# A change to a kernel

A Trainium2 kernel in raw Bass. Each change is traced through the code before it is run; then its result is given, and at the end why.

## The inputs

The reference program's inputs, by name, type and shape:

~~~text
x: float32 [32, 128, 512]
ctx_2048: float32 [32, 128, 512]
L0_attn_Wq: float32 [512, 512]
L0_attn_Wk: float32 [512, 512]
L0_attn_Wv: float32 [512, 512]
L0_attn_Wo: float32 [512, 512]
L0_xattn_gamma: float32 []
L0_ffn_w1: float32 [2048, 512]
L0_ffn_b1: float32 [2048]
L0_ffn_ln_g: float32 [2048]
L0_ffn_ln_b: float32 [2048]
L0_ffn_w2: float32 [512, 2048]
L0_ffn_b2: float32 [512]
~~~

## The kernel

This version passes the check below. Parts that the changes do not touch are left out, as marked.

~~~python
from contextlib import ExitStack
import concourse.bass as bass
import numpy as np
from concourse import mybir
F32 = mybir.dt.float32
F32R = mybir.dt.float32r
BF16 = mybir.dt.bfloat16
ALU = mybir.AluOpType
ACT = mybir.ActivationFunctionType
AX = mybir.AxisListType
P = 128
S = 128
D = 512
KC = D // P
NH = 16
DH = D // NH
HPC = P // DH
XH = 8
XD = S // XH
F = 2048
FC = F // P
EPS = 1e-5
MASKED = -1e30
PARTS = 3
X_PARTS = ((0, 3), (48, 2), (80, 1))
C_PARTS = (0, 0, 0, 1, 1, 2)
STACK = XD * len(C_PARTS)
ROWS = STACK + PARTS
# ... lines 29 to 41 stand in the diff
        wo_lo = sb("wo_lo", [P, KC, D], F32R)
        ident = sb("ident", [P, P])
        ident_b = sb("ident_b", [P, P], BF16)
        mask4 = sb("mask4", [P, HPC, P], BF16)
        cos = sb("cos", [P, DH])
        sin = sb("sin", [P, DH])
        xT = sb("xT", [P, D])
        xT_hi = sb("xT_hi", [P, KC, P], F32R)
        xT_lo = sb("xT_lo", [P, KC, P], F32R)
# ... lines 51 to 53 left out
        q_rot = sb("q_rot", [P, D])
        k_sin = sb("k_sin", [P, D])
        k_cos = sb("k_cos", [P, D])
        k_rot = sb("k_rot", [P, D])
        v1 = sb("v1", [P, NH, DH + 1])
        qT = sb("qT", [P, KC, P])
        kT = sb("kT", [P, KC, HPC, P])
        smax = sb("smax", [P, NH])
        prob = sb("prob", [P, NH, P])
        probT = sb("probT", [P, NH, P])
        rden = sb("rden", [P, NH])
# ... lines 65 to 67 left out
        x1_sum = sb("x1_sum", [P, D])
        bn = sb("bn", [P, 6])
        mv = sb("mv", [P, 2])
        vare = sb("vare", [P, 1])
        neg_half = sb("neg_half", [P, 1])
        rstd = sb("rstd", [P, 1])
        x1 = sb("x1", [P, D])
        x1_part = sb("x1_part", [P, PARTS, D], BF16)
        x1_rest = sb("x1_rest", [P, D])
        c_in = sb("c_in", [P, D])
        c_part = sb("c_part", [P, PARTS, D], BF16)
        c_rest = sb("c_rest", [P, D])
        bank = [ctx.enter_context(nc.psum_tensor(f"a_bank{i}", [P, D], F32)) for i in range(8)]
        v_ps, q_ps, k_ps, o_ps = bank[4], bank[5], bank[6], bank[7]
        w_ld = sem("w_ld")
        const_ld = sem("const_ld")
        w_hi_done = sem("w_hi_done")
        w_lo_done = sem("w_lo_done")
        pool_const = sem("pool_const")
        xT_ld = sem("xT_ld")
        x_ld = sem("x_ld")
        c_ld = sem("c_ld")
# ... lines 90 to 95 stand in the diff
        v_done = sem("v_done")
        q_rope = sem("q_rope")
        k_rope = sem("k_rope")
        tr_done = sem("tr_done")
        trT_done = sem("trT_done")
        score_done = sem("score_done")
        smax_done = sem("smax_done")
        sub_done = sem("sub_done")
        exp_done = sem("exp_done")
        pT_done = sem("pT_done")
        pT_act = sem("pT_act")
        pT_dve = sem("pT_dve")
        av_done = sem("av_done")
        rden_done = sem("rden_done")
        o_done = sem("o_done")
        oT_done = sem("oT_done")
        oT_hi_done = sem("oT_hi_done")
# ... lines 113 to 174 stand in the diff
        @block.gpsimd
        def _(pool):
            pool.memset(neg_half[:, :], -0.5).then_inc(pool_const, 1)
            def copy(out, in_):
                pool.sem_inc(pool_passed, 1)
# ... lines 180 to 186 stand in the diff
                pool.tensor_tensor(xT_lo[:, :, :], xT[:, :].rearrange("p (c n) -> p c n", c=KC),
# ... lines 188 to 195 stand in the diff
                for e in range(2):
                    pool.tensor_tensor(s3[:, :, e:DH:2], q3[:, :, 1 - e:DH:2],
                                       sin[:, e:DH:2].unsqueeze(1).broadcast_to([P, NH, DH // 2]),
                                       ALU.mult).then_inc(q_rope, 1)
                pool.tensor_tensor(r3, q3, cos[:, :].unsqueeze(1).broadcast_to([P, NH, DH]),
                                   ALU.mult).then_inc(q_rope, 1)
                pool.wait_ge(q_rope, 4 * b + 3)
                pool.tensor_tensor(q_rot[:, :], q_rot[:, :], q_sin[:, :], ALU.add).then_inc(q_rope, 1)
            def split3(src, part, rest, s, b):
                copy(part[:, 0, :], src).then_inc(s, 1)
                pool.wait_ge(s, 4 * b + 1)
                pool.tensor_tensor(rest, src, part[:, 0, :], ALU.subtract).then_inc(s, 1)
                pool.wait_ge(s, 4 * b + 2)
                copy(part[:, 1, :], rest).then_inc(s, 1)
# ... lines 210 to 219 stand in the diff
                pool.tensor_scalar(x1[:, :], x1_sum[:, :], mv[:, 0:1], rstd[:, 0:1], ALU.subtract,
                                   ALU.mult).then_inc(x1_done, 1)
                pool.wait_ge(x1_done, b + 1)
# ... lines 223 to 315 stand in the diff
            dve.memset(v1[:, :, :].rearrange("p h d -> p (h d)"), 1.0).then_inc(rden_done, 1)
            for n in range(4):
# ... lines 318 to 328 stand in the diff
                for e in range(2):
                    dve.tensor_tensor(s3[:, :, e:DH:2], k3[:, :, 1 - e:DH:2],
                                      sin[:, e:DH:2].unsqueeze(1).broadcast_to([P, NH, DH // 2]),
                                      ALU.mult).then_inc(k_rope, 1)
                dve.tensor_tensor(c3, k3, cos[:, :].unsqueeze(1).broadcast_to([P, NH, DH]),
                                  ALU.mult).then_inc(k_rope, 1)
                dve.wait_ge(k_rope, 4 * b + 4)
                dve.tensor_tensor(k_rot[:, :], k_cos[:, :], k_sin[:, :], ALU.add).then_inc(k_rope, 1)
            def out_low(b):
# ... lines 338 to 399 stand in the diff
                n = 0
                for a, b in ((a_hi, b_hi), (a_hi, b_lo), (a_lo, b_hi)):
                    for c in range(KC):
# ... lines 403 to 483 stand in the diff
    with ExitStack() as ctx:
        def sb(name, shape, dt=F32):
            return ctx.enter_context(nc.sbuf_tensor("b_" + name, shape, dt))
        def sem(name):
            return ctx.enter_context(nc.semaphore("b_" + name))
        xs = [[sb(f"xs{p}{g}", [ROWS, XG, D], BF16) for g in range(2)] for p in range(2)]
        cs = [[sb(f"cs{p}{g}", [ROWS, XG, D], BF16) for g in range(2)] for p in range(2)]
        ident = sb("ident", [P, P])
        cT_in = sb("cT_in", [P, KC, S])
        vT = [sb(f"vT{p}", [P, KC, XH, 2 * XD]) for p in range(2)]
        prob = [sb(f"prob{i}", [P, D]) for i in range(8)]
        smax = [sb(f"smax{g}", [P, XG * KC]) for g in range(2)]
# ... lines 496 to 501 left out
        rden = sb("rden", [P, XH * D // P])
# ... lines 503 to 506 left out
        const_ld = sem("const_ld")
# ... lines 508 to 511 left out
        score_done = sem("score_done")
        exp_done = sem("exp_done")
# ... lines 514 to 518 left out
        av_done = sem("av_done")
# ... lines 520 to 522 left out
        rden_done = sem("rden_done")
# ... lines 524 to 609 left out
            def values(s, p, first=False):
                b = 2 * s + p
                pool.wait_ge(cT_ld, 16 * b + 16)
                if not first:
                    pool.wait_ge(av_done, XH * (b - 1))
                pool.sem_inc(pool_passed, 1)
                pool.tensor_scalar(vT[p][:, :, :, 0:XD], cT_in[:, :, :].rearrange("p c (h d) -> p c h d", h=XH),
                                   1.0, 0.0, ALU.mult, ALU.add).then_inc(vT_done, 1)
# ... lines 618 to 625 left out
            def step(s, p, first, last):
                store_max(s, p, 1)
                if not last:
                    values(*after(s, p), first=first)
                    store_max(*after(s, p), 0)
# ... lines 631 to 641 left out
            def step(t, first, second=False):
                for n in range(XH):
                    for j in range(XG):
                        u = XG * n + j
                        act.wait_ge(score_done, UNITS * t + u + 1)
                        if j == 0 and not (first and n < 2):
                            act.wait_ge(av_done, XH * t + n - 1)
                        act.activation(prob[u % 8][:, :], e_ps[u % 2][:, :], ACT.Exp, scale=0.25).then_inc(
                            exp_done, 1)
                    if n == 1 and not first:
                        copy_heads(t - 1, 1, first=second)
                    if n == 5:
                        copy_heads(t, 0, first=first)
# ... lines 655 to 696 left out
            def step(s, p, first, second, last):
                t = 2 * s + p
                for n in range(XH):
                    if not last:
                        for j in range(XG):
                            unit_max(t + 1, XG * n + j)
                    if n == 0:
                        split_max(s, p, 1, first=first)
                    if n == 4 and not last:
                        split_max(*after(s, p), 0)
                    if n == 5 and not first:
                        reciprocals(t - 1, first=second)
# ... lines 709 to 777 left out
def feed_forward(nc, NB, t_in, scratch, stage, w_ld, out):
    N1 = F // D
    with ExitStack() as ctx:
        def sb(name, shape, dt=F32):
            return ctx.enter_context(nc.sbuf_tensor("c_" + name, shape, dt))
        def sem(name):
            return ctx.enter_context(nc.semaphore("c_" + name))
# ... lines 785 to 791 left out
        ident_b = sb("ident_b", [P, P], BF16)
# ... lines 793 to 799 left out
        rden = sb("rden", [P, D])
        x1 = sb("x1", [P, D])
# ... lines 802 to 852 left out
        const_ld = sem("const_ld")
# ... lines 854 to 901 left out
        out_st = sem("out_st")
        pool_passed = sem("pool_passed")
# ... lines 904 to 920 stand in the diff
                         (b1[:, :], t_in["b1"].partition_broadcast(P)),
                         (ln_g[:, :], t_in["ln_g"].partition_broadcast(P)),
                         (ln_b[:, :], t_in["ln_b"].partition_broadcast(P)),
                         (b2[:, :], t_in["b2"].partition_broadcast(P))):
                sp.dma_start(c, d).then_inc(const_ld, 16)
            def step(t, on):
                if on(0):
                    if later(t):
                        sp.wait_ge(x2_sum_done, t)
                    src = scratch["heads"][bass.ds(t * (2 * P), 2 * P), :].rearrange(
                        "(h r) q -> h r q", r=2 * XD)[:, 0:XD, :]
                    sp.dma_start(head[:, :], src).then_inc(up_ld, 16)
                    src = scratch["rden"][bass.ds(t * XH, XH), :].unsqueeze(1).broadcast_to([XH, XD, D])
                    sp.dma_start(rden[:, :], src).then_inc(up_ld, 16)
                    sp.dma_start(x1[:, :], rows(scratch["x1"], t)).then_inc(up_ld, 16)
                if on(1):
                    sp.wait_ge(x2_done, t)
                    sp.dma_start(rows(scratch["x2"], t - 1), x2[:, :]).then_inc(x2_st, 16)
                if on(5):
                    b = t - 5
                    sp.wait_ge(x2_st, 16 * b + 16)
                    if later(b):
                        sp.wait_ge(y_sum_done, b)
                    sp.dma_start(x2_again[:, :], rows(scratch["x2"], b)).then_inc(x2_again_ld, 16)
# ... lines 945 to 951 stand in the diff
        def _(pool):
            pool.memset(neg_half[:, :], -0.5).then_inc(pool_const, 1)
            pool.memset(magic[:, :], ROUND).then_inc(pool_const, 1)
            def clip(m):
                for c in range(KC):
                    part = stage[m][:, c * F:(c + 1) * F]
                    pool.wait_ge(w_scaled, KC * m + c + 1)
                    pool.tensor_scalar(part, part, ROUND - 1.0, ROUND + 1.0, ALU.max, ALU.min).then_inc(w_clipped, 1)
            def x2_norm(b):
# ... lines 961 to 970 left out
                pool.tensor_scalar(x2[:, :], x2_sum[:, :], up_mv[:, 0:1], up_rstd[:, 0:1], ALU.subtract,
                                   ALU.mult).then_inc(x2_done, 1)
# ... lines 973 to 1005 left out
            def gain(b):
                pool.wait_ge(norm_done, b + 1)
                pool.tensor_tensor(h_norm[:, :], h_norm[:, :], ln_g[:, :], ALU.mult).then_inc(gain_done, 1)
# ... lines 1009 to 1021 left out
                if on(2):
                    gain(t - 2)
            pool.wait_ge(pool_const, 2)
# ... lines 1025 to 1031 stand in the diff
            act.wait_ge(w_ld, 32)
            for c in range(KC):
                if c:
                    act.wait_ge(w_abs_done, c)
                act.activation(h_square[:, :], stage[1][:, c * F:(c + 1) * F], ACT.Abs,
                               accum_out=w_abs[:, 1, c:c + 1]).then_inc(w_abs_done, 1)
            def scale(m):
                act.wait_ge(w_red, 3 * m + 7)
                for c in range(KC):
                    part = stage[m][:, c * F:(c + 1) * F]
                    act.activation(part, part, ACT.Identity, bias=magic[:, 0:1],
                                   scale=w_scale[:, m:m + 1]).then_inc(w_scaled, 1)
# ... lines 1044 to 1056 left out
            def normalise(b):
                act.wait_ge(mid_bias_done, b + 1)
                if later(b):
                    act.wait_ge(h_ln_done, b)
                act.activation(h_norm[:, :], h_act[:, :], ACT.Identity, bias=mid_bias[:, 0:1],
                               scale=mid_rstd[:, 0:1]).then_inc(norm_done, 1)
# ... lines 1063 to 1082 left out
            def hq_transposed(b):
                for g in range(2):
# ... lines 1085 to 1087 left out
                    act.activation(hqT[:, 8 * g:8 * g + 8, :], hqT_ps[g][:, :].rearrange("p (c n) -> p c n", c=8),
                                   ACT.Copy).then_inc(hqT_done, 1)
            def step(t, on):
# ... lines 1091 to 1094 left out
                if on(2):
                    normalise(t - 2)
# ... lines 1097 to 1102 left out
                if on(0):
                    xq_transposed(t)
                if on(3):
# ... lines 1106 to 1112 stand in the diff
            for c in range(KC):
                dve.tensor_reduce(w_abs[:, 0, c:c + 1], stage[0][:, c * F:(c + 1) * F], AX.X, ALU.add,
                                  apply_absolute_value=True).then_inc(w_red, 1)
            def mean(m):
# ... lines 1117 to 1119 left out
                dve.tensor_reduce(w_sum[:, m:m + 1], w_abs[:, m, :], AX.X, ALU.add).then_inc(w_red, 1)
                dve.wait_ge(w_tot, m + 1)
                dve.tensor_scalar(w_mean[:, m:m + 1], y_ps[:, m:m + 1], 1.0 / (D * F), EPS, ALU.mult,
                                  ALU.max).then_inc(w_red, 1)
                dve.wait_ge(w_red, 3 * m + 6)
                dve.reciprocal(w_scale[:, m:m + 1], w_mean[:, m:m + 1]).then_inc(w_red, 1)
            def unshift(m):
                dst = (w1 if m == 0 else w2)[:, :, :].rearrange("p a b -> p (a b)")
                for c in range(KC):
                    dve.wait_ge(w_clipped, KC * m + c + 1)
                    dve.tensor_scalar(dst[:, c * F:(c + 1) * F], stage[m][:, c * F:(c + 1) * F], -ROUND, None,
                                      ALU.add).then_inc(w_done, 1)
# ... lines 1132 to 1202 left out
            def residual(b):
                dve.wait_ge(y_done, b + 1)
                dve.wait_ge(x2_again_ld, 16 * b + 16)
                if later(b):
                    dve.wait_ge(result_done, b)
                dve.tensor_tensor(y_sum[:, :], y[:, :], x2_again[:, :], ALU.add).then_inc(y_sum_done, 1)
# ... lines 1209 to 1233 left out
            def step(t, on):
# ... lines 1235 to 1267 left out
                if on(5):
                    residual(t - 5)
# ... lines 1270 to 1276 left out
                    quantise_h(t - 4)
            mean(0)
# ... lines 1279 to 1285 stand in the diff
            for m in range(2):
                pe.wait_ge(w_red, 3 * m + 5)
                pe.matmul(y_ps[:, m:m + 1], ones[:, :], w_sum[:, m:m + 1], start=True, stop=True).then_inc(w_tot, 1)
            def transpose_h(b, g):
                pe.wait_ge(hq_done, b + 1)
                if later(b):
                    pe.wait_ge(hqT_done, 2 * b - 1 + g)
                for c in range(8):
                    at = (8 * g + c) * P
                    last = pe.transpose(hqT_ps[g][:, c * P:(c + 1) * P], hq[:, at:at + P], ident_b[:, :])
# ... lines 1296 to 1323 left out
            def step(t, on):
                if on(3):
                    transpose_h(t - 3, 0)
                if on(0):
                    transpose_x2(t)
                if on(3):
                    transpose_h(t - 3, 1)
                if on(0):
# ... lines 1332 to 1338 stand in the diff
    x1 = dram("scratch_x1", [NB * P, D])
    x2 = dram("scratch_x2", [NB * P, D])
    x_part = dram("scratch_x_part", [NB * PARTS * P, D], BF16)
    c_part = dram("scratch_c_part", [NB * PARTS * P, D], BF16)
    heads = dram("scratch_heads", [NB * 2 * P, D])
    rden = dram("scratch_rden", [NB * XH, D])
    per_part = rden.rearrange("r (c q) -> (r c) q", q=XH * D // P)
    self_attention(nc, NB, t_in, {"x1": x1, "x_part": x_part, "c_part": c_part})
    with ExitStack() as ctx:
        stage = [ctx.enter_context(nc.sbuf_tensor(f"stage{m}", [P, KC * F], F32)) for m in range(2)]
        w_ld = ctx.enter_context(nc.semaphore("w_ld"))
# ... lines 1350 to 1366 left out
def kernel(**inputs):
# ... lines 1368 to 1370 left out
    x, ctx = a["x"], a["ctx_2048"]
    NB = x.shape[0]
# ... lines 1373 to 1387 left out
    t_in = {k[3:]: nc.dram_tensor(k, v.shape, mybir.dt.from_np(v.dtype), kind="ExternalInput").ap()
            for k, v in arrays.items()}
    for k in ("ident_b", "mask"):
        t_in[k] = t_in[k].bitcast(BF16)
# ... lines 1392 to 1395 left out
~~~

## The check

Each version is built for the chip and then run in the instruction-level simulator with its race detector on. The run must end, and the outputs must be finite and agree with the reference within bounds. A version can fail by a data race, a semaphore race, a deadlock, NaN or inf, wrong values, a read of memory that it has not written, or a refusal by the build. The simulator fills memory that was never written with NaN and refuses most reads of bytes that still belong to an earlier tile.

## Change 1, to the kernel above

~~~diff
--- before.py
+++ after.py
@@ -29,13 +29,24 @@
 ROUND = 12582912.0
 def rows(ap, b, n=P):
     return ap[bass.ds(b * n, n), :]
+def later(b):
+    return not (isinstance(b, int) and b == 0)
+def pipeline(eng, NB, depth, step, weights=None):
+    for t in range(depth + 1):
+        step(t, lambda k: k <= t)
+        if weights and t == 1:
+            weights()
+    with eng.Fori(depth + 1, NB) as t:
+        step(t, lambda k: True)
+    for t in range(NB, NB + depth):
+        step(t, lambda k: t - k < NB)
 def self_attention(nc, NB, t_in, scratch):
     with ExitStack() as ctx:
         def sb(name, shape, dt=F32):
             return ctx.enter_context(nc.sbuf_tensor("a_" + name, shape, dt))
         def sem(name):
             return ctx.enter_context(nc.semaphore("a_" + name))
-        stage = sb("stage", [P, KC, D])
+        stage = [sb(f"stage{n}", [P, KC, D]) for n in range(4)]
         w_hi = sb("w_hi", [P, KC, 3 * D], F32R)
         w_lo = sb("w_lo", [P, KC, 3 * D], F32R)
         wo_hi = sb("wo_hi", [P, KC, D], F32R)
@@ -90,6 +101,7 @@
         x1_st = sem("x1_st")
         part_st = sem("part_st")
         cpart_st = sem("cpart_st")
+        xT_hi_done = sem("xT_hi_done")
         xT_split = sem("xT_split")
         proj_done = sem("proj_done")
         q_raw_done = sem("q_raw_done")
@@ -113,62 +125,66 @@
         oT_lo_done = sem("oT_lo_done")
         out_done = sem("out_done")
         sum_done = sem("sum_done")
-        bn_done = sem("bn_done")
-        mv_done = sem("mv_done")
-        vare_done = sem("vare_done")
+        stat_done = sem("stat_done")
         rstd_done = sem("rstd_done")
         x1_done = sem("x1_done")
         x1_split = sem("x1_split")
         c_split = sem("c_split")
-        xT_hi_done = sem("xT_hi_done")
         pool_passed = sem("pool_passed")
         dve_passed = sem("dve_passed")
+        CONSTS = 4 + HPC
         block = ctx.enter_context(nc.Block())
         @block.sync
         def _(sp):
+            def load_weight(n, w):
+                sp.dma_start(stage[n][:, :, :], t_in[w]).then_inc(w_ld, 16)
+            def step(t, on):
+                if on(0):
+                    if later(t):
+                        sp.wait_ge(xT_split, t)
+                    sp.dma_start(xT[:, :], rows(t_in["xT"], t)).then_inc(xT_ld, 16)
+                if on(1):
+                    b = t - 1
+                    if later(b):
+                        sp.wait_ge(sum_done, b)
+                    sp.dma_start(x[:, :], rows(t_in["x"], b)).then_inc(x_ld, 16)
+                if on(3):
+                    b = t - 3
+                    sp.wait_ge(x1_done, b + 1)
+                    sp.dma_start(rows(scratch["x1"], b), x1[:, :]).then_inc(x1_st, 16)
+                    sp.wait_ge(x1_split, 4 * b + 4)
+                    for j in range(PARTS):
+                        dst = scratch["x_part"][bass.ds(b * PARTS * P + j * P, P), :]
+                        sp.dma_start(dst.rearrange("(d h) q -> h d q", h=XH), x1_part[:, j, :]).then_inc(
+                            part_st, 16)
+                if on(2):
+                    b = t - 2
+                    sp.wait_ge(c_split, 4 * b + 4)
+                    for j in range(PARTS):
+                        dst = scratch["c_part"][bass.ds(b * PARTS * P + j * P, P), :]
+                        sp.dma_start(dst.rearrange("(d h) q -> h d q", h=XH), c_part[:, j, :]).then_inc(
+                            cpart_st, 16)
+                if on(1):
+                    b = t - 1
+                    if later(b):
+                        sp.wait_ge(c_split, 4 * b)
+                    sp.dma_start(c_in[:, :], rows(t_in["ctx"], b)).then_inc(c_ld, 16)
+            load_weight(0, "wqT")
+            step(0, lambda k: k == 0)
             for c, d in ((ident[:, :], t_in["ident"]), (ident_b[:, :], t_in["ident_b"]), (cos[:, :], t_in["cos"]),
                          (sin[:, :], t_in["sin"])):
                 sp.dma_start(c, d).then_inc(const_ld, 16)
             for h in range(HPC):
                 sp.dma_start(mask4[:, h, :], t_in["mask"]).then_inc(const_ld, 16)
-            for n, w in enumerate((t_in["wqT"], t_in["wkT"], t_in["wvT"], t_in["woT"])):
-                if n:
-                    sp.wait_ge(w_lo_done, n)
-                sp.dma_start(stage[:, :, :], w).then_inc(w_ld, 16)
-                if n < 2:
-                    if n:
-                        sp.wait_ge(xT_split, n)
-                    sp.dma_start(xT[:, :], rows(t_in["xT"], n)).then_inc(xT_ld, 16)
-            sp.dma_start(c_in[:, :], rows(t_in["ctx"], 0)).then_inc(c_ld, 16)
-            def stores(b):
-                sp.wait_ge(x1_done, b + 1)
-                sp.dma_start(rows(scratch["x1"], b), x1[:, :]).then_inc(x1_st, 16)
-                sp.wait_ge(x1_split, 4 * b + 4)
-                for j in range(PARTS):
-                    dst = scratch["x_part"][bass.ds(b * PARTS * P + j * P, P), :]
-                    sp.dma_start(dst.rearrange("(d h) q -> h d q", h=XH), x1_part[:, j, :]).then_inc(part_st, 16)
-            def step(t, ahead=2):
-                first = isinstance(t, int) and t == 0
-                if not first:
-                    sp.wait_ge(sum_done, t)
-                sp.dma_start(x[:, :], rows(t_in["x"], t)).then_inc(x_ld, 16)
-                if ahead > 1:
-                    sp.wait_ge(xT_split, t + 2)
-                    sp.dma_start(xT[:, :], rows(t_in["xT"], t + 2)).then_inc(xT_ld, 16)
-                if not first:
-                    stores(t - 1)
-                sp.wait_ge(c_split, 4 * t + 4)
-                for j in range(PARTS):
-                    dst = scratch["c_part"][bass.ds(t * PARTS * P + j * P, P), :]
-                    sp.dma_start(dst.rearrange("(d h) q -> h d q", h=XH), c_part[:, j, :]).then_inc(cpart_st, 16)
-                if ahead > 0:
-                    sp.dma_start(c_in[:, :], rows(t_in["ctx"], t + 1)).then_inc(c_ld, 16)
-            step(0)
-            with sp.Fori(1, NB - 2) as t:
-                step(t)
-            step(NB - 2, ahead=1)
-            step(NB - 1, ahead=0)
-            stores(NB - 1)
+            load_weight(1, "wkT")
+            load_weight(2, "wvT")
+            load_weight(3, "woT")
+            for t in range(1, 4):
+                step(t, lambda k: k <= t)
+            with sp.Fori(4, NB) as t:
+                step(t, lambda k: True)
+            for t in range(NB, NB + 3):
+                step(t, lambda k: t - k < NB)
             sp.wait_ge(x1_st, 16 * NB)
             sp.wait_ge(part_st, 16 * PARTS * NB)
             sp.wait_ge(cpart_st, 16 * PARTS * NB)
@@ -180,7 +196,7 @@
                 return pool.tensor_scalar(out, in_, 1.0, 0.0, ALU.mult, ALU.add)
             def split_xT(b):
                 pool.wait_ge(xT_ld, 16 * b + 16)
-                if not (isinstance(b, int) and b == 0):
+                if later(b):
                     pool.wait_ge(proj_done, 3 * b)
                 copy(xT_hi[:, :, :], xT[:, :].rearrange("p (c n) -> p c n", c=KC)).then_inc(xT_hi_done, 1)
                 pool.wait_ge(xT_hi_done, b + 1)
@@ -188,8 +204,8 @@
                                    xT_hi[:, :, :].bitcast(F32), ALU.subtract).then_inc(xT_split, 1)
             def rope_q(b):
                 pool.wait_ge(q_raw_done, b + 1)
-                if not (isinstance(b, int) and b == 0):
-                    pool.wait_ge(tr_done, 2 * b - 1)
+                if later(b):
+                    pool.wait_ge(tr_done, 2 * b)
                 q3 = q_raw[:, :].rearrange("p (h d) -> p h d", h=NH)
                 s3 = q_sin[:, :].rearrange("p (h d) -> p h d", h=NH)
                 r3 = q_rot[:, :].rearrange("p (h d) -> p h d", h=NH)
@@ -210,10 +226,12 @@
                 pool.wait_ge(s, 4 * b + 3)
                 pool.tensor_tensor(part[:, 2, :], rest, part[:, 1, :], ALU.subtract).then_inc(s, 1)
             def norm_x1(b):
-                pool.wait_ge(vare_done, b + 1)
+                pool.wait_ge(stat_done, 3 * b + 3)
+                if later(b):
+                    pool.wait_ge(x1_done, b)
                 pool.tensor_tensor(rstd[:, :], vare[:, :], neg_half[:, :], ALU.pow).then_inc(rstd_done, 1)
                 pool.wait_ge(rstd_done, b + 1)
-                if not (isinstance(b, int) and b == 0):
+                if later(b):
                     pool.wait_ge(x1_st, 16 * b)
                     pool.wait_ge(part_st, 16 * PARTS * b)
                 pool.sem_inc(pool_passed, 1)
@@ -223,93 +241,88 @@
                 split3(x1[:, :], x1_part, x1_rest[:, :], x1_split, b)
             def split_ctx(b):
                 pool.wait_ge(c_ld, 16 * b + 16)
-                if not (isinstance(b, int) and b == 0):
+                if later(b):
                     pool.wait_ge(cpart_st, 16 * PARTS * b)
                 split3(c_in[:, :], c_part, c_rest[:, :], c_split, b)
+            def step(t, on):
+                if on(2):
+                    split_ctx(t - 2)
+                if on(0):
+                    split_xT(t)
+                    rope_q(t)
+                if on(2):
+                    norm_x1(t - 2)
             pool.wait_ge(pool_const, 1)
-            pool.wait_ge(const_ld, 16 * (4 + HPC))
-            split_xT(0)
-            rope_q(0)
-            split_xT(1)
-            rope_q(1)
-            split_xT(2)
-            split_ctx(0)
-            def step(t, rope=True, xT_too=True):
-                norm_x1(t - 1)
-                if rope:
-                    rope_q(t + 1)
-                if xT_too:
-                    split_xT(t + 2)
-                split_ctx(t)
-            with pool.Fori(1, NB - 2) as t:
-                step(t)
-            step(NB - 2, xT_too=False)
-            step(NB - 1, rope=False, xT_too=False)
-            norm_x1(NB - 1)
+            pool.wait_ge(const_ld, 16 * CONSTS)
+            pipeline(pool, NB, 2, step)
         @block.scalar
         def _(act):
             for n in range(4):
                 act.wait_ge(w_ld, 16 * n + 16)
                 dst = w_hi[:, :, n * D:(n + 1) * D] if n < 3 else wo_hi[:, :, :]
-                act.activation(dst, stage[:, :, :], ACT.Copy).then_inc(w_hi_done, 1)
+                act.activation(dst, stage[n][:, :, :], ACT.Copy).then_inc(w_hi_done, 1)
             def query(b):
                 act.wait_ge(proj_done, 3 * b + 1)
-                if not (isinstance(b, int) and b == 0):
+                if later(b):
                     act.wait_ge(q_rope, 4 * b)
                 act.activation(q_raw[:, :], q_ps[:, :], ACT.Copy).then_inc(q_raw_done, 1)
             def values(b):
                 act.wait_ge(proj_done, 3 * b + 3)
-                if not (isinstance(b, int) and b == 0):
+                if later(b):
                     act.wait_ge(av_done, 2 * b)
                 else:
                     act.wait_ge(rden_done, 1)
                 act.activation(v1[:, :, 0:DH], v_ps[:, :].rearrange("p (h d) -> p h d", h=NH),
                                ACT.Copy).then_inc(v_done, 1)
-            def transposed(t):
-                act.wait_ge(tr_done, 2 * t + 1)
-                act.activation(qT[:, :, :], q_ps[:, :].rearrange("p (c n) -> p c n", c=KC),
-                               ACT.Copy).then_inc(trT_done, 1)
-                act.wait_ge(tr_done, 2 * t + 2)
+            def k_transposed(b):
+                act.wait_ge(tr_done, 2 * b + 1)
+                if later(b):
+                    act.wait_ge(score_done, 4 * b)
                 for j in range(HPC):
                     lo, hi = DH * j, DH * (j + 1)
                     last = act.activation(kT[lo:hi, :, j, :],
                                           k_ps[lo:hi, :].rearrange("p (c n) -> p c n", c=KC), ACT.Copy)
                 last.then_inc(trT_done, 1)
-            def probabilities(t):
-                for g in range(2):
-                    act.wait_ge(sub_done, 4 * t + 2 * g + 2)
-                    act.activation(prob[:, 8 * g:8 * g + 8, :], prob[:, 8 * g:8 * g + 8, :], ACT.Exp,
-                                   scale=float(1.0 / np.sqrt(np.float32(DH)))).then_inc(exp_done, 1)
-            def prob_transposed(t):
-                for g in range(2):
-                    act.wait_ge(pT_done, 4 * t + g + 1)
-                    if g == 0 and not (isinstance(t, int) and t == 0):
-                        act.wait_ge(av_done, 2 * t)
-                    act.activation(probT[:, 4 * g:4 * g + 4, :], bank[g][:, :].rearrange("p (h n) -> p h n", h=4),
-                                   ACT.Copy).then_inc(pT_act, 1)
+            def q_transposed(b):
+                act.wait_ge(tr_done, 2 * b + 2)
+                act.activation(qT[:, :, :], q_ps[:, :].rearrange("p (c n) -> p c n", c=KC),
+                               ACT.Copy).then_inc(trT_done, 1)
+            def exponentials(b, g):
+                act.wait_ge(sub_done, 4 * b + 2 * g + 2)
+                act.activation(prob[:, 8 * g:8 * g + 8, :], prob[:, 8 * g:8 * g + 8, :], ACT.Exp,
+                               scale=float(1.0 / np.sqrt(np.float32(DH)))).then_inc(exp_done, 1)
+            def prob_transposed(b, g):
+                act.wait_ge(pT_done, 4 * b + g + 1)
+                if g == 0 and later(b):
+                    act.wait_ge(av_done, 2 * b)
+                act.activation(probT[:, 4 * g:4 * g + 4, :], bank[g][:, :].rearrange("p (h n) -> p h n", h=4),
+                               ACT.Copy).then_inc(pT_act, 1)
             def out_high(b):
                 act.wait_ge(oT_done, b + 1)
-                if not (isinstance(b, int) and b == 0):
+                if later(b):
                     act.wait_ge(out_done, b)
                 act.activation(oT_hi[:, :, :], o_ps[:, :].rearrange("p (c n) -> p c n", c=KC),
                                ACT.Copy).then_inc(oT_hi_done, 1)
-            query(0)
-            values(0)
-            def step(t, before=True, after=True):
-                if before:
+            def step(t, on):
+                if on(0):
+                    query(t)
+                if on(1):
+                    exponentials(t - 1, 1)
+                if on(0):
+                    k_transposed(t)
+                if on(1):
+                    prob_transposed(t - 1, 0)
+                if on(0):
+                    q_transposed(t)
+                if on(1):
+                    prob_transposed(t - 1, 1)
+                if on(0):
+                    values(t)
+                if on(1):
                     out_high(t - 1)
-                transposed(t)
-                probabilities(t)
-                if after:
-                    query(t + 1)
-                prob_transposed(t)
-                if after:
-                    values(t + 1)
-            step(0, before=False)
-            with act.Fori(1, NB - 1) as t:
-                step(t)
-            step(NB - 1, after=False)
-            out_high(NB - 1)
+                if on(0):
+                    exponentials(t, 0)
+            pipeline(act, NB, 1, step)
         @block.vector
         def _(dve):
             dve.memset(kT[:, :, :, :].rearrange("p c j n -> p (c j n)"), 0.0).then_inc(k_rope, 1)
@@ -318,11 +331,11 @@
                 dve.wait_ge(w_hi_done, n + 1)
                 hi, lo = ((w_hi[:, :, n * D:(n + 1) * D], w_lo[:, :, n * D:(n + 1) * D]) if n < 3
                           else (wo_hi[:, :, :], wo_lo[:, :, :]))
-                dve.tensor_tensor(lo, stage[:, :, :], hi.bitcast(F32), ALU.subtract).then_inc(w_lo_done, 1)
+                dve.tensor_tensor(lo, stage[n][:, :, :], hi.bitcast(F32), ALU.subtract).then_inc(w_lo_done, 1)
             def rope_k(b):
                 dve.wait_ge(proj_done, 3 * b + 2)
-                if not (isinstance(b, int) and b == 0):
-                    dve.wait_ge(tr_done, 2 * b)
+                if later(b):
+                    dve.wait_ge(tr_done, 2 * b - 1)
                 k3 = k_ps[:, :].rearrange("p (h d) -> p h d", h=NH)
                 s3 = k_sin[:, :].rearrange("p (h d) -> p h d", h=NH)
                 c3 = k_cos[:, :].rearrange("p (h d) -> p h d", h=NH)
@@ -338,62 +351,75 @@
                 dve.wait_ge(oT_hi_done, b + 1)
                 dve.tensor_tensor(oT_lo[:, :, :], o_ps[:, :].rearrange("p (c n) -> p c n", c=KC),
                                   oT_hi[:, :, :].bitcast(F32), ALU.subtract).then_inc(oT_lo_done, 1)
-            def shifted(t):
-                for g in range(4):
-                    s3 = bank[g][:, :].rearrange("p (h n) -> p h n", h=4)
-                    dve.wait_ge(score_done, 4 * t + g + 1)
-                    dve.tensor_reduce(smax[:, 4 * g:4 * g + 4], s3, AX.X, ALU.max).then_inc(smax_done, 1)
-                    dve.wait_ge(smax_done, 4 * t + g + 1)
-                    if g == 0 and not (isinstance(t, int) and t == 0):
-                        dve.wait_ge(pT_done, 4 * t)
-                    dve.tensor_tensor(prob[:, 4 * g:4 * g + 4, :], s3,
-                                      smax[:, 4 * g:4 * g + 4].unsqueeze(2).broadcast_to([P, 4, P]),
-                                      ALU.subtract).then_inc(sub_done, 1)
+            def maxima(b, g):
+                dve.wait_ge(score_done, 4 * b + g + 1)
+                dve.tensor_reduce(smax[:, 4 * g:4 * g + 4], bank[g][:, :].rearrange("p (h n) -> p h n", h=4), AX.X,
+                                  ALU.max).then_inc(smax_done, 1)
+            def shift(b, g):
+                dve.wait_ge(smax_done, 4 * b + g + 1)
+                if later(b):
+                    dve.wait_ge(pT_done, 4 * b - 3 + g)
+                dve.tensor_tensor(prob[:, 4 * g:4 * g + 4, :], bank[g][:, :].rearrange("p (h n) -> p h n", h=4),
+                                  smax[:, 4 * g:4 * g + 4].unsqueeze(2).broadcast_to([P, 4, P]),
+                                  ALU.subtract).then_inc(sub_done, 1)
             def residual(b):
                 dve.wait_ge(out_done, b + 1)
                 dve.wait_ge(x_ld, 16 * b + 16)
-                if not (isinstance(b, int) and b == 0):
+                if later(b):
                     dve.wait_ge(x1_done, b)
                 dve.tensor_tensor(x1_sum[:, :], v_ps[:, :], x[:, :], ALU.add).then_inc(sum_done, 1)
+            def statistics(b):
                 dve.wait_ge(sum_done, b + 1)
-                dve.bn_stats(bn[:, :], x1_sum[:, :]).then_inc(bn_done, 1)
-                dve.wait_ge(bn_done, b + 1)
+                dve.bn_stats(bn[:, :], x1_sum[:, :]).then_inc(stat_done, 1)
+                dve.wait_ge(stat_done, 3 * b + 1)
                 dve.sem_inc(dve_passed, 1)
-                dve.bn_aggr(mv[:, :], bn[:, :]).then_inc(mv_done, 1)
-                dve.wait_ge(mv_done, b + 1)
-                dve.tensor_scalar(vare[:, :], mv[:, 1:2], EPS, None, ALU.add).then_inc(vare_done, 1)
-            def prob_transposed(t):
-                for g in range(2, 4):
-                    dve.wait_ge(pT_done, 4 * t + g + 1)
-                    dve.tensor_copy(probT[:, 4 * g:4 * g + 4, :],
-                                    bank[g][:, :].rearrange("p (h n) -> p h n", h=4)).then_inc(pT_dve, 1)
-            def normalise(t):
-                for g, av in enumerate((o_ps, bank[0])):
-                    a3 = av[:, 0:8 * (DH + 1)].rearrange("p (h d) -> p h d", h=8)
-                    dve.wait_ge(av_done, 2 * t + g + 1)
-                    dve.reciprocal(rden[:, 8 * g:8 * g + 8], a3[:, :, DH]).then_inc(rden_done, 1)
-                    dve.wait_ge(rden_done, 2 * t + g + 2)
-                    dve.tensor_tensor(o[:, 8 * g:8 * g + 8, :], a3[:, :, 0:DH],
-                                      rden[:, 8 * g:8 * g + 8].unsqueeze(2).broadcast_to([P, 8, DH]),
-                                      ALU.mult).then_inc(o_done, 1)
-            dve.wait_ge(const_ld, 16 * (4 + HPC))
-            rope_k(0)
-            def step(t, before=True, after=True):
-                if before:
+                dve.bn_aggr(mv[:, :], bn[:, :]).then_inc(stat_done, 1)
+                dve.wait_ge(stat_done, 3 * b + 2)
+                dve.tensor_scalar(vare[:, :], mv[:, 1:2], EPS, None, ALU.add).then_inc(stat_done, 1)
+            def prob_transposed(b, g):
+                dve.wait_ge(pT_done, 4 * b + g + 1)
+                if g == 2 and later(b):
+                    dve.wait_ge(av_done, 2 * b - 1)
+                dve.tensor_copy(probT[:, 4 * g:4 * g + 4, :],
+                                bank[g][:, :].rearrange("p (h n) -> p h n", h=4)).then_inc(pT_dve, 1)
+            def normalise(b, g):
+                av = (o_ps, bank[0])[g]
+                a3 = av[:, 0:8 * (DH + 1)].rearrange("p (h d) -> p h d", h=8)
+                dve.wait_ge(av_done, 2 * b + 2 - g)
+                dve.reciprocal(rden[:, 8 * g:8 * g + 8], a3[:, :, DH]).then_inc(rden_done, 1)
+                dve.wait_ge(rden_done, 2 * b + 3 - g)
+                if later(b):
+                    dve.wait_ge(oT_done, b)
+                dve.tensor_tensor(o[:, 8 * g:8 * g + 8, :], a3[:, :, 0:DH],
+                                  rden[:, 8 * g:8 * g + 8].unsqueeze(2).broadcast_to([P, 8, DH]),
+                                  ALU.mult).then_inc(o_done, 1)
+            def step(t, on):
+                if on(0):
+                    rope_k(t)
+                if on(1):
+                    prob_transposed(t - 1, 2)
+                    prob_transposed(t - 1, 3)
+                    normalise(t - 1, 1)
+                    normalise(t - 1, 0)
+                if on(0):
+                    maxima(t, 0)
+                    shift(t, 0)
+                if on(1):
                     out_low(t - 1)
-                shifted(t)
-                if before:
+                if on(0):
+                    maxima(t, 1)
+                    maxima(t, 2)
+                    shift(t, 1)
+                    shift(t, 2)
+                if on(1):
                     residual(t - 1)
-                if after:
-                    rope_k(t + 1)
-                prob_transposed(t)
-                normalise(t)
-            step(0, before=False)
-            with dve.Fori(1, NB - 1) as t:
-                step(t)
-            step(NB - 1, after=False)
-            out_low(NB - 1)
-            residual(NB - 1)
+                if on(0):
+                    maxima(t, 3)
+                    shift(t, 3)
+                if on(1):
+                    statistics(t - 1)
+            dve.wait_ge(const_ld, 16 * CONSTS)
+            pipeline(dve, NB, 1, step)
         @block.tensor
         def _(pe):
             def triple(out, a_hi, a_lo, b_hi, b_lo):
@@ -403,81 +429,104 @@
                         last = pe.matmul(out, a[:, c, :], b[:, c, :], start=(n == 0), stop=(n == 3 * KC - 1))
                         n += 1
                 return last
-            def projections(b):
-                pe.wait_ge(xT_split, b + 1)
-                for n, (ps, at) in enumerate(((q_ps, 0), (k_ps, 1), (v_ps, 2))):
-                    if isinstance(b, int) and b == 0:
-                        pe.wait_ge(w_lo_done, at + 1)
-                    elif n < 2:
-                        pe.wait_ge(trT_done, 2 * b - 1 + n)
-                    elif not (isinstance(b, int) and b == 1):
+            def project(b, n):
+                ps = (q_ps, k_ps, v_ps)[n]
+                if n == 0:
+                    pe.wait_ge(xT_split, b + 1)
+                if not later(b):
+                    pe.wait_ge(w_lo_done, n + 1)
+                if n < 2 and later(b):
+                    pe.wait_ge(trT_done, 2 * b - n)
+                if n == 2 and later(b):
+                    if isinstance(b, int) and b == 1:
+                        pe.wait_ge(v_done, 1)
+                    else:
                         pe.wait_ge(sum_done, b - 1)
+                cols = slice(n * D, (n + 1) * D)
+                triple(ps[:, :], xT_hi, xT_lo, w_hi[:, :, cols], w_lo[:, :, cols]).then_inc(proj_done, 1)
+            def transpose(b, src, dst, ready, at):
+                pe.wait_ge(ready, at)
+                for c in range(KC):
+                    last = pe.transpose(dst[:, c * P:(c + 1) * P], src[:, c * P:(c + 1) * P], ident[:, :])
+                last.then_inc(tr_done, 1)
+            def scores(b, c):
+                if c == 0:
+                    pe.wait_ge(trT_done, 2 * b + 2)
+                if later(b):
+                    if c < 2:
+                        pe.wait_ge(pT_act, 2 * b - 1 + c)
                     else:
-                        pe.wait_ge(v_done, 1)
-                    cols = slice(at * D, (at + 1) * D)
-                    triple(ps[:, :], xT_hi, xT_lo, w_hi[:, :, cols], w_lo[:, :, cols]).then_inc(proj_done, 1)
-            def transposes(t):
-                pe.wait_ge(q_rope, 4 * t + 4)
-                for c in range(KC):
-                    last = pe.transpose(q_ps[:, c * P:(c + 1) * P], q_rot[:, c * P:(c + 1) * P], ident[:, :])
-                last.then_inc(tr_done, 1)
-                pe.wait_ge(k_rope, 4 * t + 5)
-                for c in range(KC):
-                    last = pe.transpose(k_ps[:, c * P:(c + 1) * P], k_rot[:, c * P:(c + 1) * P], ident[:, :])
-                last.then_inc(tr_done, 1)
-            def scores(t):
-                pe.wait_ge(trT_done, 2 * t + 2)
-                for c in range(KC):
-                    pe.matmul(bank[c][:, :], qT[:, c, :], kT[:, c, :, :].rearrange("p j n -> p (j n)"),
-                              start=True, stop=False)
-                    pe.matmul(bank[c][:, :], ident_b[:, :], mask4[:, :, :].rearrange("p j n -> p (j n)"),
-                              start=False, stop=True).then_inc(score_done, 1)
-            def out_transposes(b):
+                        pe.wait_ge(pT_dve, 2 * b - 3 + c)
+                    if c == 0:
+                        pe.wait_ge(o_done, 2 * b - 1)
+                pe.matmul(bank[c][:, :], qT[:, c, :], kT[:, c, :, :].rearrange("p j n -> p (j n)"),
+                          start=True, stop=False)
+                pe.matmul(bank[c][:, :], ident_b[:, :], mask4[:, :, :].rearrange("p j n -> p (j n)"),
+                          start=False, stop=True).then_inc(score_done, 1)
+            def transpose_out(b):
                 pe.wait_ge(o_done, 2 * b + 2)
                 for c in range(KC):
                     last = pe.transpose(o_ps[:, c * P:(c + 1) * P],
                                         o[:, c * HPC:(c + 1) * HPC, :].rearrange("p h d -> p (h d)"), ident[:, :])
                 last.then_inc(oT_done, 1)
-            def out_projection(b, before_v):
+            def out_projection(b):
                 pe.wait_ge(oT_hi_done, b + 1)
                 pe.wait_ge(oT_lo_done, b + 1)
-                pe.wait_ge(v_done, before_v)
+                if isinstance(b, int) and b == NB - 1:
+                    pe.wait_ge(v_done, NB)
+                else:
+                    pe.wait_ge(v_done, b + 2)
+                if not later(b):
+                    pe.wait_ge(w_lo_done, 4)
                 triple(v_ps[:, :], oT_hi, oT_lo, wo_hi, wo_lo).then_inc(out_done, 1)
-            def attend(t):
-                for g in range(4):
-                    pe.wait_ge(exp_done, 2 * t + g // 2 + 1)
-                    for h in range(4 * g, 4 * g + 4):
-                        last = pe.transpose(bank[g][:, (h % 4) * P:(h % 4 + 1) * P], prob[:, h, :], ident[:, :])
-                    last.then_inc(pT_done, 1)
-                pe.wait_ge(v_done, t + 1)
-                for g, av in enumerate((o_ps, bank[0])):
-                    pe.wait_ge(pT_act, 2 * t + 2)
-                    if g:
-                        pe.wait_ge(pT_dve, 2 * t + 2)
-                    for h in range(8):
-                        last = pe.matmul(av[:, h * (DH + 1):(h + 1) * (DH + 1)], probT[:, 8 * g + h, :],
-                                         v1[:, 8 * g + h, :], start=True, stop=True)
-                    last.then_inc(av_done, 1)
-            pe.wait_ge(const_ld, 16 * (4 + HPC))
-            projections(0)
-            def step(t, before=True, after=True):
-                if before:
-                    out_transposes(t - 1)
-                transposes(t)
-                scores(t)
-                if before:
-                    out_projection(t - 1, t + 1)
-                if after:
-                    projections(t + 1)
-                attend(t)
-            step(0, before=False)
-            step(1)
-            with pe.Fori(2, NB - 1) as t:
-                step(t)
-            step(NB - 1, after=False)
-            out_transposes(NB - 1)
-            pe.wait_ge(w_lo_done, 4)
-            out_projection(NB - 1, NB)
+            def transpose_prob(b, g):
+                pe.wait_ge(exp_done, 2 * b + g // 2 + 1)
+                for h in range(4 * g, 4 * g + 4):
+                    last = pe.transpose(bank[g][:, (h % 4) * P:(h % 4 + 1) * P], prob[:, h, :], ident[:, :])
+                last.then_inc(pT_done, 1)
+            def attend(b, g):
+                av = (o_ps, bank[0])[g]
+                if g:
+                    pe.wait_ge(v_done, b + 1)
+                    pe.wait_ge(pT_dve, 2 * b + 2)
+                    pe.wait_ge(pT_act, 2 * b + 1)
+                else:
+                    pe.wait_ge(pT_act, 2 * b + 2)
+                    if later(b):
+                        pe.wait_ge(oT_lo_done, b)
+                for h in range(8):
+                    last = pe.matmul(av[:, h * (DH + 1):(h + 1) * (DH + 1)], probT[:, 8 * g + h, :],
+                                     v1[:, 8 * g + h, :], start=True, stop=True)
+                last.then_inc(av_done, 1)
+            def step(t, on):
+                if on(1):
+                    project(t - 1, 1)
+                if on(2):
+                    for g in range(4):
+                        transpose_prob(t - 2, g)
+                if on(1):
+                    transpose(t - 1, k_rot, k_ps, k_rope, 4 * (t - 1) + 5)
+                    transpose(t - 1, q_rot, q_ps, q_rope, 4 * (t - 1) + 4)
+                    project(t - 1, 2)
+                if on(2):
+                    attend(t - 2, 1)
+                    attend(t - 2, 0)
+                if on(1):
+                    scores(t - 1, 0)
+                if on(2):
+                    transpose_out(t - 2)
+                if on(1):
+                    scores(t - 1, 1)
+                if on(0):
+                    project(t, 0)
+                if on(1):
+                    scores(t - 1, 2)
+                if on(2):
+                    out_projection(t - 2)
+                if on(1):
+                    scores(t - 1, 3)
+            pe.wait_ge(const_ld, 16 * CONSTS)
+            pipeline(pe, NB, 2, step)
 def cross_attention(nc, NB, t_in, scratch, ffn_stage, ffn_ld):
     XG = XH // 2
     UNITS = XH * KC
@@ -904,17 +953,6 @@
         dve_passed = sem("dve_passed")
         CONSTS = 6
         block = ctx.enter_context(nc.Block())
-        def later(b):
-            return not (isinstance(b, int) and b == 0)
-        def pipeline(eng, depth, step, weights=None):
-            for t in range(depth + 1):
-                step(t, lambda k: k <= t)
-                if weights and t == 1:
-                    weights()
-            with eng.Fori(depth + 1, NB) as t:
-                step(t, lambda k: True)
-            for t in range(NB, NB + depth):
-                step(t, lambda k: t - k < NB)
         @block.sync
         def _(sp):
             for c, d in ((ones[:, :], t_in["ones"]), (ident_b[:, :], t_in["ident_b"]),
@@ -945,7 +983,7 @@
                 if on(6):
                     sp.wait_ge(result_done, t - 5)
                     sp.dma_start(rows(out, t - 6), result[:, :]).then_inc(out_st, 16)
-            pipeline(sp, 6, step)
+            pipeline(sp, NB, 6, step)
             sp.wait_ge(out_st, 16 * NB)
             sp.wait_ge(x2_st, 16 * NB)
         @block.gpsimd
@@ -1025,7 +1063,7 @@
             clip(0)
             clip(1)
             pool.wait_ge(const_ld, 16 * CONSTS)
-            pipeline(pool, 5, step)
+            pipeline(pool, NB, 5, step)
         @block.scalar
         def _(act):
             act.wait_ge(pool_const, 2)
@@ -1106,7 +1144,7 @@
                     hq_transposed(t - 3)
             scale(0)
             scale(1)
-            pipeline(act, 3, step)
+            pipeline(act, NB, 3, step)
         @block.vector
         def _(dve):
             dve.wait_ge(w_ld, 32)
@@ -1279,7 +1317,7 @@
             mean(1)
             unshift(0)
             dve.wait_ge(const_ld, 16 * CONSTS)
-            pipeline(dve, 5, step, weights=lambda: unshift(1))
+            pipeline(dve, NB, 5, step, weights=lambda: unshift(1))
         @block.tensor
         def _(pe):
             pe.wait_ge(const_ld, 16 * CONSTS)
@@ -1332,7 +1370,7 @@
                     multiply_up(t)
                 if on(3):
                     multiply_down(t - 3)
-            pipeline(pe, 3, step)
+            pipeline(pe, NB, 3, step)
 def decoder_layer(nc, NB, t_in, out):
     def dram(name, shape, dt=F32):
         return nc.dram_tensor(name, shape, dt, kind="Internal").ap()
~~~

### Trace

1. Hunks in order.
 - `later` and `pipeline` move to module level, and `pipeline` gains NB.
 - `stage` becomes four [P, KC, D] buffers.
 - `bn_done`, `mv_done` and `vare_done` merge into `stat_done`. `xT_hi_done` moves.
 - SP: `load_weight`, a four-deep `step`, and the weight loads with their waits changed (`w_ld`, `xT_ld`, `x_ld`, `c_ld`).
 - Pool: `rope_q` waits `tr_done` 2b, `norm_x1` waits `stat_done`, new step order.
 - ACT: k is copied before q (`trT_done`), and exponentials and probT are split by g.
 - DVE: maxima, shift, normalise and statistics are split, and av counts are swapped.
 - PE: a two-deep step with `project`, `scores` and `attend` pieces over banks 0-7.
 - FFN: five `pipeline` calls pass NB.

2. Space. Each `stage[n]` is 4*512*4 = 8192 B per partition, so growth is 24 KiB. The four w tensors take 64 KiB, the stages 32 KiB, and the remaining printed tensors plus a few 2 KiB ones come to about 72 KiB. That is about 168 KiB of about 208 KiB, so it fits.

3. SP weight loads. The removed loop held `if n: sp.wait_ge(w_lo_done, n)` before each `w_ld` DMA. `w_lo_done` n follows `w_hi_done` n, which follows ACT's `w_ld` 16n, so only one `w_ld` DMA was ever in flight. The new order is `load_weight(0, "wqT")`, `step(0, ...)`, eight constant loads, then `load_weight(1..3)`. Which waits stand between them? `step(0)` runs only `on(0)`, where `later(0)` is False, so it waits for nothing. The constant loads have no wait either. All four weight DMAs can therefore be in flight on one semaphore.

4. The reader is ACT: `act.wait_ge(w_ld, 16 * n + 16)`, then `act.activation(dst, stage[n][:, :, :], ACT.Copy)`. Does `w_ld` >= 16 mean wqT landed? Each DMA raises the semaphore by 16 in separate pieces. The Trainium skill, on why a DMA increments its semaphore by 16, states that two DMAs in flight sharing one semaphore can let such a wait pass early, because the later DMA's engine completions fill the count. It also says completion is not FIFO per issuing engine. For n = 0, 12 pieces of wqT and 4 of wkT give 16 while part of `stage[0]` is unwritten. The same holds for thresholds 32 and 48; only 64 is a full total. Separate stage buffers remove the overwrite hazard, not this ambiguity.

5. Does another wait close it? ACT has nothing before that wait, so `const_ld` is not consulted. DVE waits `w_hi_done`, which is downstream. Nothing orders the wqT increments against those of wkT, so the question stays open as a fault.

6. Other SP loads. xT(t) waits `xT_split` t, which follows `xT_ld` 16t. x(b) waits `sum_done` b, after `x_ld` 16b. c_in(b) waits `c_split` 4b. These keep one load in flight. The `part_st` groups are three DMAs awaited at 48b, and the next group needs `x1_split`, whose Pool ops follow `part_st` 48b, so the totals are exact. `const_ld` is awaited only at its full 16*8.

7. PE counts. `proj_done` runs (0,0)=1, (0,1)=2, (0,2)=3, (1,0)=4, matching 3b+n+1. `tr_done` gives k 2b+1 and q 2b+2, matched by `k_transposed`, `q_transposed`, `rope_k` (2b-1) and `rope_q` (2b). `project` waits `trT_done` 2b-n: 2b is the q copy of b-1, 2b-1 the k copy. Both PSUM reuses are ordered.

8. v_ps. `project(b,2)` waits `sum_done` b-1, the read of `out_projection(b-2)`; b = 1 waits `v_done` 1. `out_projection(b)` waits `v_done` b+2, and for the last b = NB-1 (t = NB+1, an int) it waits NB. Ordered.

9. Banks 0-3. `scores(b,0)` waits `pT_act` 2b-1 and `o_done` 2b-1 (normalise(b-1,1), which runs first). c=1 waits `pT_act` 2b; c=2,3 wait `pT_dve` 2b-1 and 2b. `transpose_prob` waits `exp_done`, after the shifts read the bank. `attend(b,1)` overwrites bank 0 after `pT_act` 2b+1. o_ps: `attend(b,0)` waits `oT_lo_done` b, after both oT copies, and `transpose_out` waits `o_done` 2b+2. No bank conflict.

10. SBUF reuse. kT waits `score_done` 4b, and qT follows it on ACT. probT waits `av_done` 2b on ACT and 2b-1 on DVE, since `attend(.,1)` runs first. prob waits `pT_done` 4b-3+g. o waits `oT_done` b. rden counts 2b+2 then 2b+3 after the memset's 1. bn, mv and vare follow `residual`'s `x1_done` b, and `stat_done` 3b+1, 3b+2, 3b+3 match. All closed.

11. Deadlock at t = 2 and in the middle. PE step 2 needs `xT_split` 3 for `project(2,0)`; xT(2) is issued before SP waits `sum_done` 1, and Pool's preceding `split_ctx(0)` has c_in from SP step 1. In PE step t+1, `attend(t-1,0)` needs ACT `prob_transposed(t-1,1)`, which sits after `q_transposed(t)`; PE transposes q(t) before attending. DVE `out_low(t-1)` sits after `maxima(t,0)`, and PE issues `scores(t,0)` before `transpose_out(t-1)`. No cycle appears. The tail at SP t = NB+2 runs only `on(3)`, b = NB-1.

12. FFN: sp, pool, act, dve and pe all pass NB, and `weights=` stays a keyword, so the signature agrees.

13. Weighing. Pipelining counts hold everywhere traced. The one fault is `w_ld`: partial waits at 16, 32 and 48 with four unordered DMAs outstanding. It is met at ACT's first instruction and does not depend on data. The forecast is a semaphore race, with the matching stale read of `stage[n]` as its consequence. The remaining doubt is whether the check treats same-queue DMA increments as ordered.

Verdict before the run: it fails with a semaphore race (chance of passing: 14 in 100).

### Result

The version failed with a semaphore race.

~~~text
SemaphoreRace: Activation (I-438) waits for semaphore $100 a_w_ld >= 16, which can be met by SP (I-52) (incremented it to 16) and also by SP (I-64) (incremented it to 64): on hardware the wait may pass after either.
~~~

## Trying a fix

Step 4 of the trace found it: Activation's first wait, `a_w_ld >= 16`, counts SP's wqT load (I-52, to 16) but can be met with pieces of later loads, up to woT's (I-64, to 64). Each load needs its own semaphore; restored waits would serialise the four.

~~~diff
--- before.py
+++ after.py
@@ -91,5 +91,5 @@
         bank = [ctx.enter_context(nc.psum_tensor(f"a_bank{i}", [P, D], F32)) for i in range(8)]
         v_ps, q_ps, k_ps, o_ps = bank[4], bank[5], bank[6], bank[7]
-        w_ld = sem("w_ld")
+        w_ld = [sem(f"w_ld{n}") for n in range(4)]
         const_ld = sem("const_ld")
         w_hi_done = sem("w_hi_done")
@@ -138,5 +138,5 @@
         def _(sp):
             def load_weight(n, w):
-                sp.dma_start(stage[n][:, :, :], t_in[w]).then_inc(w_ld, 16)
+                sp.dma_start(stage[n][:, :, :], t_in[w]).then_inc(w_ld[n], 16)
             def step(t, on):
                 if on(0):
@@ -259,5 +259,5 @@
         def _(act):
             for n in range(4):
-                act.wait_ge(w_ld, 16 * n + 16)
+                act.wait_ge(w_ld[n], 16)
                 dst = w_hi[:, :, n * D:(n + 1) * D] if n < 3 else wo_hi[:, :, :]
                 act.activation(dst, stage[n][:, :, :], ACT.Copy).then_inc(w_hi_done, 1)
~~~

Each of the four semaphores receives one DMA's 16 and is awaited at 16, so no other load can fill its count; DVE still reads `stage[n]` behind `w_hi_done`. SBUF use is unchanged and three semaphores are added. The other SP loads keep one transfer in flight or are awaited at their full total. The remaining risk is a second fault in the new pipeline that this early race hid, though the traced counts and orders hold. Chance of passing: 87 in 100.

The patched version passed the check.

The pass confirms that the shared count was the reported fault and that no other fault stops the check; the patched version was not run on a chip. The patch cures the fault: each wait now counts one load's full 16. The four loads can still be in flight together, so no overlap is given up; the price is three more semaphores. No other printed place needs the same repair.

## Why change 1 failed

The deciding rule, from the message and the Trainium skill's DMA page: loads in flight on a shared semaphore can fill a partial count with each other's engine completions. Before the change, `sp.wait_ge(w_lo_done, n)` stood ahead of each later weight load and kept one outstanding. That page reports stale data on trn2, so a chip could copy an incomplete `stage[0]`. No chip run is shown.

The trace in hindsight. The forecast was right. Step 4 decided it, with step 3 supplying the removed wait. Step 2's total rested on left-out buffer lines ("a few 2 KiB ones"). The result settles step 13's doubt "whether the check treats same-queue DMA increments as ordered": it does not. The patched version differs from the failing one only in the `w_ld` lines and passes, so the counts of steps 6 to 12 met no objection in the simulator. The trace named no second fault, and none appeared.

To carry over. When a change removes the waits between DMA loads that share one semaphore, check for every wait on it that each increment which the wait does not count is ordered after the wait, or after the increments that it counts. Where neither holds, wait for the full total of the loads in flight, restore an ordering wait, or give each load its own semaphore; separate destination buffers do not make a partial count safe.
